# A change to a kernel

A Trainium2 kernel in Tile for eight cores. Each change is traced through the code before it is run; then its result is given, and at the end why.

## The inputs

From the reference program:

~~~python
kernel_name = 'mk_seq_preln_d1_jaxref_r8_05b1f2'
~~~

The reference program's inputs, by name, type and shape, before any split over the cores:

~~~text
L0_attn_x: bfloat16 [2, 2048, 256]
L0_attn_wq: bfloat16 [256, 256]
L0_attn_wk: bfloat16 [256, 256]
L0_attn_wv: bfloat16 [256, 256]
L0_attn_wo: bfloat16 [256, 256]
L0_attn_fq1_w: bfloat16 [16, 16]
L0_attn_fq1_b: bfloat16 [16]
L0_attn_fq2_w: bfloat16 [16, 16]
L0_attn_fq2_b: bfloat16 [16]
L0_attn_fk1_w: bfloat16 [16, 16]
L0_attn_fk1_b: bfloat16 [16]
L0_attn_fk2_w: bfloat16 [16, 16]
L0_attn_fk2_b: bfloat16 [16]
L0_attn_norm_w: bfloat16 [16]
L0_ffn_w_router: bfloat16 [256, 32]
L0_ffn_corr_bias: bfloat16 [32]
L0_ffn_gate_w: bfloat16 [32, 256, 176]
L0_ffn_up_w: bfloat16 [32, 256, 176]
L0_ffn_down_w: bfloat16 [32, 176, 256]
L0_ffn_sh_gate_w: bfloat16 [256, 352]
L0_ffn_sh_up_w: bfloat16 [256, 352]
L0_ffn_sh_down_w: bfloat16 [352, 256]
~~~

## The kernel

This version passes the check below.

~~~python
import numpy as np
import ml_dtypes
import concourse.bass as bass
import concourse.tile as tile
from concourse import mybir
from concourse.replica_groups import get_cc_xor_peer_info
BF = mybir.dt.bfloat16
F32 = mybir.dt.float32
ALU = mybir.AluOpType
ACTF = mybir.ActivationFunctionType
AX = mybir.AxisListType
GROUPS = [list(range(8))]
EPS = 1e-5
BIG = 1e30
NU = 96
WHY = "a one-hot selection of 0..31, or a sum bounded by the number of routed pairs"
BASE = 8
JL = 7
def input_shard_spec():
    return {"L0_attn_x": ("core_a", ("core_b", "hbm"), None)}
def _consts():
    p = np.arange(128)
    ident = np.eye(128)
    bm = (p[:, None] // 16 == p[None, :] // 16).astype(np.float64)
    caus = (p[:, None] <= p[None, :]).astype(np.float64)
    ec = (p[:, None] % 16 == np.arange(16)[None, :]).astype(np.float64)
    er = np.zeros((128, 128))
    er[:16] = ec.T
    cst = np.concatenate([ident, bm, caus, ec, er], axis=1).astype(ml_dtypes.bfloat16)
    tri = (p[:, None] < p[None, :]).astype(np.float64)
    isl = np.tile(np.arange(32), (128, 1)).astype(np.float64)
    cst2 = np.concatenate([tri, isl, np.tile(np.arange(512) - 256, (128, 1))], axis=1).astype(ml_dtypes.bfloat16)
    u = np.arange(NU)
    row = lambda a: np.tile(np.asarray(a, dtype=np.float64)[None, :], (128, 1))
    e32 = np.arange(32)
    par = np.stack([(p // 16) % 2 == 0, (p // 16) % 2 == 1], axis=1).astype(np.float32)
    cf = np.concatenate([
        row(u), row(32 * u + 1), row(p // 16),
        (p[:, None] < e32[None, :]).astype(np.float64), p[:, None].astype(np.float64), row(32 * np.arange(16)),
        row(31 - e32), 31.0 - p[:, None], np.ones((128, 1)), row(np.arange(8)), par,
        p[:, None] // 32 == np.arange(4)[None, :], p[:, None] + 128 * np.arange(4)[None, :] - 256], axis=1).astype(np.float32)
    coef = np.zeros((8, 128, 8, 128))
    for r in range(8):
        for s in range(8):
            if s // 4 == r // 4 and s < r:
                coef[r, :, s, :] = ident
    coef = coef.reshape(8 * 128, 8 * 128).astype(ml_dtypes.bfloat16)
    return cst, coef, cst2, cf
def kernel(tc, ins, outs):
    nc = tc.nc
    I = {k[3:]: v for k, v in ins.items()}
    out = outs[0]
    cst_np, coef_np, cst2_np, cf_np = _consts()
    cst_d = nc.inline_tensor(cst_np, name="cst")
    coef_d = nc.inline_tensor(coef_np, name="coef")
    cst2_d = nc.inline_tensor(cst2_np, name="cst2")
    cf_d = nc.inline_tensor(cf_np, name="cf")
    from contextlib import ExitStack
    with ExitStack() as es:
        wp = es.enter_context(tc.sbuf_pool(name="wp", bufs=1))
        es2 = ExitStack()
        wa = es2.enter_context(tc.sbuf_pool(name="wa", bufs=1))
        sp = es2.enter_context(tc.sbuf_pool(name="sp", bufs=3))
        ps = es.enter_context(tc.psum_pool(name="ps", bufs=6))
        pa = es.enter_context(tc.psum_pool(name="pa", bufs=2))
        def bank(dt=F32, pool=None):
            n = 512 if dt == F32 else 1024
            return ps.tile([128, n], dt, name="bank", tag="bank")
        x_sb = wa.tile([128, 4, 256], BF, name="x_sb")
        xv = I["attn_x"].rearrange("b (c p) d -> p (b c) d", p=128)
        fw = wa.tile([16, 4, 16], BF, name="fw")
        bv = wa.tile([16, 4], BF, name="bv")
        bvn = wa.tile([16, 1], BF, name="bvn")
        cst = wp.tile([128, 528], BF, name="cst_sb")
        W = {n: wa.tile([128, 2, 256], BF, name=n) for n in ("wk", "wq", "wv", "wo")}
        ld = lambda eng, n: eng.dma_start(out=W[n][:], in_=I["attn_" + n].rearrange("(g p) h -> p g h", p=128))
        ldf = lambda eng, i, n: eng.dma_start(out=fw[:, i, :], in_=I["attn_" + n][:, :])
        ldb = lambda eng, i, n: eng.dma_start(out=bv[:, i : i + 1], in_=I["attn_" + n].rearrange("(p o) -> p o", o=1))
        nc.sync.dma_start(out=x_sb[:, 0:2, :], in_=xv[:, 0:2, :])
        nc.scalar.dma_start(out=x_sb[:, 2:4, :], in_=xv[:, 2:4, :])
        ldf(nc.sync, 2, "fk1_w")
        ldf(nc.sync, 3, "fk2_w")
        nc.scalar.dma_start(out=cst[:], in_=cst_d[:, :])
        ld(nc.sync, "wk")
        ld(nc.sync, "wv")
        for i_, n_ in enumerate(("fk1_b", "fk2_b", "fq1_b", "fq2_b")):
            ldb(nc.gpsimd, i_, n_)
        ldf(nc.gpsimd, 0, "fq1_w")
        ldf(nc.gpsimd, 1, "fq2_w")
        nc.gpsimd.dma_start(out=bvn[:], in_=I["attn_norm_w"].rearrange("(p o) -> p o", o=1))
        ld(nc.sync, "wq")
        cf = wp.tile([128, cf_np.shape[1]], F32, name="cf_sb")
        nc.sync.dma_start(out=cf[:], in_=cf_d[:, :])
        pid = nc.sync.partition_id()
        coef = wa.tile([128, 8, 128], BF, name="coef_sb")
        nc.sync.dma_start(out=coef[:].rearrange("p s f -> p (s f)"), in_=coef_d[bass.ds(pid * 128, 128), :])
        ld(nc.sync, "wo")
        ident, bm, caus, ecol = cst[:, 0:128], cst[:, 128:256], cst[:, 256:384], cst[:, 384:400]
        erep = cst[0:16, 400:528]
        wr = wa.tile([128, 2, 32], BF, name="wr")
        nc.sync.dma_start(out=wr[:], in_=I["ffn_w_router"].rearrange("(p i) e -> p i e", i=2))
        cb = wa.tile([128, 32], BF, name="cb")
        nc.sync.dma_start(out=cb[:], in_=I["ffn_corr_bias"].rearrange("(o e) -> o e", o=1).broadcast_to([128, 32]))
        cst2 = wp.tile([128, 672], BF, name="cst2_sb")
        nc.sync.dma_start(out=cst2[:], in_=cst2_d[:, :])
        tri, isl, itok = cst2[:, 0:128], cst2[:, 128:160], cst2[:, 160:672]
        o_ = 0
        CF = {}
        for k_, w_ in (("iu", NU), ("u32", NU), ("p16", 128), ("lt", 32), ("ecol", 1), ("k32", 16), ("tier", 32), ("tiec", 1), ("one", 1), ("r8", 8), ("par", 2), ("m4", 4), ("tv", 4)):
            CF[k_] = cf[:, o_ : o_ + w_]
            o_ += w_
        GU = wp.tile([128, 32, 2, 2, 176], BF, name="GU")
        shg = wp.tile([128, 2, 352], BF, name="shg")
        shu = wp.tile([128, 2, 352], BF, name="shu")
        shd = wp.tile([128, 3, 256], BF, name="shd")
        def ld_gu(g, q):
            n = "ffn_up_w" if g else "ffn_gate_w"
            nc.sync.dma_start(out=GU[:, q * 8 : q * 8 + 8, g].rearrange("p e i m -> p e (i m)"),
                              in_=I[n][q * 8 : q * 8 + 8].rearrange("e (p i) m -> p e (i m)", i=2))
        def ld_shared():
            nc.sync.dma_start(out=shg[:], in_=I["ffn_sh_gate_w"].rearrange("(p i) m -> p i m", i=2))
            nc.sync.dma_start(out=shu[:], in_=I["ffn_sh_up_w"].rearrange("(p i) m -> p i m", i=2))
            nc.sync.dma_start(out=shd[:, 0:2, :], in_=I["ffn_sh_down_w"][0:256, :].rearrange("(j p) h -> p j h", p=128))
            nc.sync.dma_start(out=shd[0:96, 2, :], in_=I["ffn_sh_down_w"][256:352, :])
        for q in range(2):
            ld_gu(0, q)
        keep = wp.tile([128, 512], BF, name="keep")
        nc.vector.memset(keep[:], 0.0)
        epst = wp.tile([128, 2], F32, name="epst")
        nc.vector.memset(epst[:, 0:1], EPS)
        nc.vector.memset(epst[:, 1:2], 16 * EPS)
        zz = wp.tile([1, 512], BF, name="zz")
        nc.vector.memset(zz[:], 0.0)
        ones = wp.tile([128, 128], BF, name="ones")
        nc.vector.memset(ones[:], 1.0)
        warm = wp.tile([128, 2], F32, name="warm")
        nc.scalar.activation(warm[:, 0:1], epst[:, 0:1], ACTF.Sqrt)
        def rsq(o, a, k, n, scale=1.0):
            t = sp.tile([128, n], F32, name=f"rsqt{n}")
            nc.scalar.activation(t[:], a, ACTF.Sqrt, bias=epst[:, k : k + 1], scale=scale)
            nc.vector.reciprocal(o, t[:])
            return t
        def zero(t, n=512):
            nc.tensor.matmul(t, lhsT=zz[:, 0:128], rhs=zz[:, 0:n], start=True, stop=False, skip_group_check=True)
        def fill(p, n):
            if p.dtype == BF:
                for _ in range(n // 128):
                    nc.tensor.transpose(p[:, 0:128], keep[:, 0:128], keep[:, 0:128])
                return
            while n > 0:
                w = min(n, 512)
                nc.tensor.matmul(p[:, 0:w], lhsT=keep[:, 0:128], rhs=keep[:, 0:w], start=True, stop=True)
                n -= w
        def mm(o, l, r, start=True, stop=True, acc=False):
            if acc:
                nc.tensor.matmul(o, lhsT=l, rhs=r, start=False, stop=False, skip_group_check=True)
            else:
                nc.tensor.matmul(o, lhsT=l, rhs=r, start=start, stop=stop)
        PE, ACT, DVE, POOL, SP = (mybir.EngineType.PE, mybir.EngineType.Activation, mybir.EngineType.DVE, mybir.EngineType.Pool, mybir.EngineType.SP)
        manual = ExitStack()
        manual.enter_context(tc.manual_schedule(engines={PE, ACT, DVE, POOL}))
        mv = wa.tile([128, 4, 2], F32, name="mv")
        rs1 = wa.tile([128, 4], F32, name="rs1")
        nm1 = wa.tile([128, 4], F32, name="nm1")
        st1 = wa.tile([128, 4, 6], F32, name="st1")
        fwr = [wa.tile([16, 2, 8, 16], BF, name=f"fwr{i}") for i in range(2)]
        bd = [wa.tile([128, 2, 128], BF, name=f"bd{i}") for i in range(2)]
        Wk = [wa.tile([128, 2, 2, 128], BF, name=f"Wk{i}") for i in range(2)]
        Wq = [wa.tile([128, 2, 2, 128], BF, name=f"Wq{i}") for i in range(2)]
        Wv = wa.tile([128, 2, 256], BF, name="Wv")
        Wo = wa.tile([128, 2, 256], BF, name="Wo")
        xnT = [wa.tile([128, 512], BF, name=f"xnT{i}") for i in range(2)]
        bc = wa.tile([128, 4], F32, name="bc")
        bcn = wa.tile([128, 1], F32, name="bcn")
        csum = wa.tile([128, 32], F32, name="csum")
        def fwrep(w):
            nc.vector.tensor_copy(fwr[w][:], fw[:, 2 * w : 2 * w + 2, :].unsqueeze(2).broadcast_to([16, 2, 8, 16]))
        FB = [1024, 4096]
        def bdmm(w):
            pb = bank()
            fill(pb, FB[w])
            for i in range(2):
                mm(pb[:, i * 128 : (i + 1) * 128], fwr[w][:, i].rearrange("p h f -> p (h f)"), erep)
            return pb
        def bdmul(w, pb):
            nc.vector.tensor_mul(bd[w][:], pb[:, 0:256].rearrange("p (i f) -> p i f", i=2), bm.unsqueeze(1).broadcast_to([128, 2, 128]))
        def composite(n, dst, w, i):
            pt = bank()
            for g in range(2):
                mm(pt[:, g * 256 : (g + 1) * 256], W[n][:, g, i * 128 : (i + 1) * 128], bd[w][:].rearrange("p a f -> p (a f)"))
            return pt
        def transposeW(n):
            pv = bank(BF)
            fill(pv, 512 if n == "wv" else 0)
            for i in range(2):
                for g in range(2):
                    nc.tensor.transpose(pv[:, i * 256 + g * 128 : i * 256 + (g + 1) * 128], W[n][:, g, i * 128 : (i + 1) * 128], ident)
            return pv
        flat4 = lambda t: t[:].rearrange("p a b f -> p (a b f)")
        for c in range(4):
            nc.vector.bn_stats(st1[:, c, :], x_sb[:, c, :])
        fwrep(1)
        pbk = bdmm(1)
        for c in range(4):
            nc.vector.bn_aggr(mv[:, c, :], st1[:, c, :])
        t_ = sp.tile([128, 4], F32, name="rsqt4")
        nc.scalar.activation(t_[:], mv[:, :, 1], ACTF.Sqrt, bias=epst[:, 0:1])
        bdmul(1, pbk)
        pv = transposeW("wv")
        nc.vector.reciprocal(rs1[:], t_[:])
        nc.vector.scalar_tensor_tensor(nm1[:], mv[:, :, 0], -1.0, rs1[:], ALU.mult, ALU.mult)
        ck = [composite("wk", Wk, 1, i) for i in range(2)]
        ptx = [bank(BF) for _ in range(2)]
        xns = [sp.tile([128, 256], BF, name="xn", bufs=4) for _ in range(4)]
        for c in range(3):
            nc.vector.tensor_scalar(xns[c][:], x_sb[:, c, :], mv[:, c, 0:1], rs1[:, c : c + 1], ALU.subtract, ALU.mult)
        nc.scalar.activation(xns[3][:], x_sb[:, 3, :], ACTF.Identity, bias=nm1[:, 3:4], scale=rs1[:, 3:4])
        for c in range(4):
            for i in range(2):
                nc.tensor.transpose(ptx[i][:, c * 128 : (c + 1) * 128], xns[c][:, i * 128 : (i + 1) * 128], ident)
        nc.scalar.copy(flat4(Wk[0]), ck[0][:])
        nc.vector.tensor_copy(flat4(Wk[1]), ck[1][:])
        nc.scalar.copy(xnT[0][:], ptx[0][:, 0:512])
        nc.vector.tensor_copy(xnT[1][:], ptx[1][:, 0:512])
        pb2 = bank()
        mm(pb2[:, 0:4], erep, bv[:])
        nc.vector.tensor_copy(bc[:], pb2[:, 0:4])
        fwrep(0)
        pbq = bdmm(0)
        bdmul(0, pbq)
        def pmm(Wx, b, a):
            p = bank()
            for i in range(2):
                mm(p[:], Wx[i][:, b, a, :], xnT[i][:], start=(i == 0), stop=(i == 1))
            return p
        def pact(p, i1):
            t1 = sp.tile([128, 512], F32, name="t1")
            nc.scalar.activation(t1[:], p[:], ACTF.Identity, bias=bc[:, i1 : i1 + 1])
            return t1
        def pmul(p, t1, i2, name):
            r = wa.tile([128, 512], BF, name=name)
            nc.vector.scalar_tensor_tensor(r[:], p[:], bc[:, i2 : i2 + 1], t1[:], ALU.add, ALU.mult)
            return r
        def parity(b):
            for e in range(2):
                t = wa.tile([128, 512], BF, name=f"kP{b}{e}")
                nc.vector.tensor_scalar_mul(t[:], kT[b][:], CF["par"][:, e : e + 1])
                kP[b][e] = t
        kT, kP = [], [[None] * 2, [None] * 2]
        ktm = wa.tile([128, 2, 4, 128], BF, name="ktm")
        vtm = wa.tile([128, 4, 256], BF, name="vtm")
        tot = wa.tile([128, 2, 128], BF, name="tot")
        mine = wa.tile([128, 32], BF, name="mine")
        def vproj(h):
            p = bank()
            for k in range(2):
                c = h * 2 + k
                for i in range(2):
                    mm(p[:, k * 256 : (k + 1) * 256], xnT[i][:, c * 128 : (c + 1) * 128], Wv[:, i, :], start=(i == 0), stop=(i == 1))
            nc.scalar.copy(vtm[:, 2 * h : 2 * h + 2, :].rearrange("p c f -> p (c f)"), p[:])
        def ktrans(b):
            pk = bank(BF)
            for c in range(4):
                nc.tensor.transpose(pk[:, c * 128 : (c + 1) * 128], kT[b][:, c * 128 : (c + 1) * 128], ident)
            nc.vector.tensor_copy(ktm[:, b].rearrange("p c f -> p (c f)"), pk[:, 0:512])
        def ptotal(b):
            pt = bank()
            for c in range(4):
                mm(pt[:, 0:128], vtm[:, c, b * 128 : (b + 1) * 128], ktm[:, b, c, :], start=(c == 0), stop=(c == 3))
            nc.vector.tensor_mul(tot[:, b, :], pt[:, 0:128], bm)
        p0 = pmm(Wk, 0, 0)
        ta = pact(p0, 0)
        cq = [composite("wq", Wq, 0, 0)]
        p1 = pmm(Wk, 0, 1)
        nc.scalar.copy(flat4(Wq[0]), cq[0][:])
        cq.append(composite("wq", Wq, 0, 1))
        kT.append(pmul(p1, ta, 1, "kT0"))
        p0 = pmm(Wk, 1, 0)
        nc.scalar.copy(flat4(Wq[1]), cq[1][:])
        tb = pact(p0, 0)
        p1 = pmm(Wk, 1, 1)
        kT.append(pmul(p1, tb, 1, "kT1"))
        qT = []
        p0 = pmm(Wq, 0, 0)
        ta = pact(p0, 2)
        p1 = pmm(Wq, 0, 1)
        parity(0)
        qT.append(pmul(p1, ta, 3, "qT0"))
        nc.scalar.copy(Wv[:].rearrange("p i f -> p (i f)"), pv[:, 0:512])
        p0 = pmm(Wq, 1, 0)
        ta = pact(p0, 2)
        p1 = pmm(Wq, 1, 1)
        parity(1)
        qT.append(pmul(p1, ta, 3, "qT1"))
        vproj(0)
        ktrans(0)
        vproj(1)
        ktrans(1)
        oacc = [pa.tile([128, 512], F32, name="oacc", tag="acc") for _ in range(2)]
        oc = lambda c: oacc[c // 2][:, (c % 2) * 256 : (c % 2 + 1) * 256]
        sms = [[] for _ in range(4)]
        for t in oacc:
            zero(t[:])
        def att_s(c):
            cs = slice(c * 128, (c + 1) * 128)
            bks = [bank() for _ in range(4)]
            fill(bks[0], (0, 0, 512, 1024)[c])
            for b in range(2):
                for e in range(2):
                    for rg in range(4):
                        rsl = slice(rg * 32, rg * 32 + 32)
                        k4 = b * 2 + e
                        mm(bks[rg][:, k4 * 128 : (k4 + 1) * 128], kP[b][e][rsl, cs], qT[b][rsl, cs])
            return bks
        def att_e(c, bks):
            for rg in range(4):
                bk = bks[rg]
                sm = sp.tile([128, 4, 128], BF, name="sm", bufs=12)
                if rg % 2 == 0:
                    nc.vector.tensor_mul(sm[:], bk[:].rearrange("p (k f) -> p k f", k=4), caus.unsqueeze(1).broadcast_to([128, 4, 128]))
                else:
                    s0 = sp.tile([128, 4, 128], BF, name="s0", bufs=6)
                    nc.scalar.copy(s0[:].rearrange("p k f -> p (k f)"), bk[:])
                    nc.gpsimd.affine_select(out=sm[:], in_=s0[:], pattern=[[0, 4], [1, 128]], compare_op=ALU.is_ge, fill=0.0, base=0, channel_multiplier=-1)
                sms[c].append(sm)
        def att_o(c):
            cs = slice(c * 128, (c + 1) * 128)
            o = oc(c)
            for b in range(2):
                if c > 0:
                    mm(o[:, b * 128 : (b + 1) * 128], qT[b][:, cs], pre[b][:, c - 1, :], acc=True)
            for rg in (0, 2, 1, 3):
                for b in range(2):
                    for e in range(2):
                        h = b * 8 + rg * 2 + e
                        mm(o[:, h * 16 : (h + 1) * 16], sms[c][rg][:, b * 2 + e, :], vtm[:, c, h * 16 : (h + 1) * 16], acc=True)
        def att_x(c):
            cs = slice(c * 128, (c + 1) * 128)
            for b in range(2):
                mm(oc(c)[:, b * 128 : (b + 1) * 128], qT[b][:, cs], cross[:, b, :], acc=True)
        x2T = wp.tile([128, 2, 512], BF, name="x2T")
        x2b = wp.tile([128, 4, 256], BF, name="x2b")
        comb = wp.tile([128, 4, 32], BF, name="comb")
        msk = wp.tile([128, 4, 32], BF, name="msk")
        r2 = wa.tile([128, 4], F32, name="r2")
        rh2 = wa.tile([128, 4], F32, name="rh2")
        nm2 = wa.tile([128, 4], F32, name="nm2")
        nmu = wa.tile([128, 4], F32, name="nmu")
        mv2 = wa.tile([128, 4, 2], F32, name="mv2")
        sc = wa.tile([128, 4, 32], F32, name="sc")
        on = wa.tile([128, 4, 256], BF, name="on")
        hl = wa.tile([128, 2, 4, 256], BF, name="hl")
        hlT = wa.tile([128, 2, 2, 512], BF, name="hlT")
        accs = []
        def accv(c):
            return accs[c // 2][:, (c % 2) * 256 : (c % 2 + 1) * 256]
        ss = [wa.tile([128, 32], F32, name=f"ss{i}") for i in range(2)]
        rr = [wa.tile([128, 32], F32, name=f"rr{i}") for i in range(2)]
        rt = [wa.tile([128, 32], F32, name=f"rt{i}") for i in range(2)]
        def post_a1(hf):
            sq = sp.tile([128, 512], F32, name="sq")
            nc.scalar.activation(sq[:], oacc[hf][:], ACTF.Square)
            if hf == 0:
                nc.vector.tensor_copy(bcn[:], pb3[:, 0:1])
                nc.vector.tensor_copy(csum[:], pb3[:, 32:64])
            nc.vector.reduce_sum(ss[hf][:], sq[:].rearrange("p (h e) -> p h e", e=16), axis=AX.X)
        def post_a15(hf):
            nc.scalar.activation(rt[hf][:], ss[hf][:], ACTF.Sqrt, bias=epst[:, 1:2], scale=1.0 / 16)
        def post_a2(hf):
            nc.vector.reciprocal(rr[hf][:], rt[hf][:])
            nc.vector.tensor_mul(on[:, 2 * hf : 2 * hf + 2, :].rearrange("p c (h e) -> p (c h) e", e=16), oacc[hf][:].rearrange("p (h e) -> p h e", e=16),
                                 rr[hf][:].unsqueeze(2).broadcast_to([128, 32, 16]))
        def post_b1(hf):
            pt = bank(BF)
            fill(pt, (1024, 512)[hf])
            for k in range(4):
                nc.tensor.transpose(pt[:, k * 128 : (k + 1) * 128], on[:, 2 * hf + k // 2, (k % 2) * 128 : (k % 2 + 1) * 128], ident)
            onT = sp.tile([128, 2, 2, 128], BF, name="onT")
            nc.scalar.copy(onT[:].rearrange("p c b t -> p (c b t)"), pt[:, 0:512])
            return onT
        def post_b2(hf, onT):
            a = pa.tile([128, 512], F32, name="acc", tag="acc")
            fill(a, (256, 256)[hf])
            accs.append(a)
            nc.tensor.matmul(a[:], lhsT=ident, rhs=x_sb[:, 2 * hf : 2 * hf + 2, :].rearrange("p c d -> p (c d)"), start=True, stop=False, skip_group_check=True)
            for k in range(2):
                for b in range(2):
                    mm(a[:, k * 256 : (k + 1) * 256], onT[:, k, b, :], Wo[:, b, :], acc=True)
        flat2 = lambda t: t.rearrange("p c d -> p (c d)")
        def post_hi(hf):
            nc.scalar.copy(flat2(hl[:, 0, 2 * hf : 2 * hf + 2, :]), accs[hf][:])
        def post_lo(hf):
            nc.vector.tensor_tensor(flat2(hl[:, 1, 2 * hf : 2 * hf + 2, :]), accs[hf][:], flat2(hl[:, 0, 2 * hf : 2 * hf + 2, :]), ALU.subtract)
        def post_t(hf, q, cp):
            hs = slice(hf * 256, hf * 256 + 256)
            pf = bank(BF)
            fill(pf, 512 if hf == 0 else 0)
            for i in range(2):
                for k in range(2):
                    nc.tensor.transpose(pf[:, (i * 2 + k) * 128 : (i * 2 + k + 1) * 128], hl[:, q, 2 * hf + k, i:256:2], ident)
            cp(hlT[:, q, :, hs], pf[:, 0:512].rearrange("p (i t) -> p i t", i=2))
        def post_stats(hf):
            hs = slice(2 * hf, 2 * hf + 2)
            st = sp.tile([128, 2, 6], F32, name="st")
            for k in range(2):
                nc.vector.bn_stats(st[:, k, :], accv(2 * hf + k))
            for k in range(2):
                nc.vector.bn_aggr(mv2[:, 2 * hf + k, :], st[:, k, :])
            nc.vector.tensor_scalar_mul(nmu[:, hs], mv2[:, hs, 0], -1.0)
        def post_sq2(hf):
            hs = slice(2 * hf, 2 * hf + 2)
            t = sp.tile([128, 2], F32, name="rsqt2")
            nc.scalar.activation(t[:], mv2[:, hs, 1], ACTF.Sqrt, bias=epst[:, 0:1])
            return t
        def post_r2(hf, t):
            hs = slice(2 * hf, 2 * hf + 2)
            nc.vector.reciprocal(r2[:, hs], t[:])
            nc.vector.tensor_scalar_mul(rh2[:, hs], r2[:, hs], 0.5)
            nc.vector.tensor_mul(nm2[:, hs], nmu[:, hs], r2[:, hs])
        def post_router(hf):
            pl = bank()
            fill(pl, 512 * hf)
            for k in range(2):
                c = 2 * hf + k
                for q in range(2):
                    for i in range(2):
                        mm(pl[:, k * 32 : (k + 1) * 32], hlT[:, q, i, c * 128 : (c + 1) * 128], wr[:, i, :], start=(q + i == 0), stop=(q + i == 2))
            return pl
        def post_logit(hf, pl):
            lg = sp.tile([128, 2, 32], F32, name="lg")
            th = sp.tile([128, 2, 32], F32, name="th")
            for k in range(2):
                c = 2 * hf + k
                nc.vector.scalar_tensor_tensor(lg[:, k, :], csum[:], nmu[:, c : c + 1], pl[:, k * 32 : (k + 1) * 32], ALU.mult, ALU.add)
                nc.scalar.activation(th[:, k, :], lg[:, k, :], ACTF.Tanh, scale=rh2[:, c : c + 1])
            return th
        def post_x2(hf, k):
            c = 2 * hf + k
            nc.scalar.activation(x2b[:, c, :], accv(c), ACTF.Identity, bias=nm2[:, c : c + 1], scale=r2[:, c : c + 1])
        def post_x2T(hf):
            hs = slice(hf * 256, hf * 256 + 256)
            pf = bank(BF)
            fill(pf, (1536, 1536)[hf])
            for i in range(2):
                for k in range(2):
                    nc.tensor.transpose(pf[:, (i * 2 + k) * 128 : (i * 2 + k + 1) * 128], x2b[:, 2 * hf + k, i:256:2], ident)
            nc.scalar.copy(x2T[:, :, hs], pf[:, 0:512].rearrange("p (i t) -> p i t", i=2))
        def post_f(hf, th):
            hs = slice(2 * hf, 2 * hf + 2)
            scf = sc[:, hs, :].rearrange("p c e -> p (c e)")
            nc.vector.tensor_scalar(scf, th[:].rearrange("p c e -> p (c e)"), 0.5, 0.5, ALU.mult, ALU.add)
            yield
            sf = sp.tile([128, 2, 32], F32, name="sf")
            nc.vector.tensor_add(sf[:], sc[:, hs, :], cb[:].unsqueeze(1).broadcast_to([128, 2, 32]))
            yield
            s4 = sf[:].rearrange("p c (g t a) -> p (c g) t a", t=2, a=2)
            mx = sp.tile([128, 16, 2], F32, name="mx")
            mn = sp.tile([128, 16, 2], F32, name="mn")
            nc.vector.tensor_max(mx[:], s4[:, :, :, 0], s4[:, :, :, 1])
            yield
            nc.vector.tensor_tensor(mn[:], s4[:, :, :, 0], s4[:, :, :, 1], ALU.min)
            a1 = sp.tile([128, 16], F32, name="a1")
            a2 = sp.tile([128, 16], F32, name="a2")
            a3 = sp.tile([128, 16], F32, name="a3")
            gs = sp.tile([128, 16], F32, name="gs")
            nc.vector.tensor_tensor(a2[:], mx[:, :, 0], mx[:, :, 1], ALU.min)
            yield
            nc.vector.tensor_max(a3[:], mn[:, :, 0], mn[:, :, 1])
            nc.vector.tensor_max(a1[:], mx[:, :, 0], mx[:, :, 1])
            yield
            nc.vector.tensor_max(a2[:], a2[:], a3[:])
            nc.vector.tensor_add(gs[:], a1[:], a2[:])
            yield
            g8 = sp.tile([128, 2, 8], F32, name="g8")
            gm = sp.tile([128, 16], F32, name="gm")
            m8 = sp.tile([128, 2, 8], F32, name="m8")
            ms = sp.tile([128, 16, 4], F32, name="ms")
            for k in range(2):
                nc.vector.max(g8[:, k, :], gs[:, k * 8 : k * 8 + 8])
            yield
            nc.vector.tensor_tensor(gm[:].rearrange("p (c g) -> p c g", c=2), gs[:].rearrange("p (c g) -> p c g", c=2),
                                    g8[:, :, 3:4].broadcast_to([128, 2, 8]), ALU.is_lt)
            yield
            nc.vector.scalar_tensor_tensor(ms[:], gm[:].unsqueeze(2).broadcast_to([128, 16, 4]), -BIG, sf[:].rearrange("p c (g k) -> p (c g) k", k=4), ALU.mult, ALU.add)
            msf = ms[:].rearrange("p (c g) k -> p c (g k)", c=2)
            for k in range(2):
                nc.vector.max(m8[:, k, :], msf[:, k, :])
            yield
            nc.vector.tensor_tensor(msk[:, hs, :], msf, m8[:, :, 5:6].broadcast_to([128, 2, 32]), ALU.is_ge)
            yield
            nc.vector.tensor_mul(comb[:, hs, :], msk[:, hs, :], sc[:, hs, :])
        V, A = nc.vector.tensor_copy, nc.scalar.copy
        for b in range(2):
            ptotal(b)
        b0 = att_s(0)
        pst = bank()
        for b in range(2):
            mm(pst[:, b * 16 : (b + 1) * 16], tot[:, b, :], ecol)
        nc.scalar.copy(mine[:], pst[:, 0:32])
        every = wa.tile([128, 8, 32], BF, name="every")
        with tc.collective(replica_groups=GROUPS, shared_outs=[every[:]], sems=1) as cc:
            (recv,) = cc.sems
            cc.remote_dma_broadcast_einops(every[:], mine[:], remote_sem=recv, repeat="R p f -> S p R f")
            att_e(0, b0)
            att_e(1, att_s(1))
            cc.wait_inc(recv, 16, acquire=[every[:]])
        gsc = wa.tile([128, 8], BF, name="gsc")
        gate_i = nc.sync.dma_start(out=gsc[:], in_=every[:, :, 0])
        with tc.issue_after(gate_i.ins if hasattr(gate_i, "ins") else gate_i):
            ld_shared()
            for q in range(2, 4):
                ld_gu(0, q)
            for q in range(4):
                ld_gu(1, q)
        pre = []
        for b in range(2):
            p = bank()
            for c in range(3):
                for k in range(c + 1):
                    mm(p[:, c * 128 : (c + 1) * 128], ktm[:, b, k, :], vtm[:, k, b * 128 : (b + 1) * 128], start=(k == 0), stop=(k == c))
            t = wa.tile([128, 3, 128], BF, name=f"pre{b}")
            nc.vector.tensor_mul(t[:], p[:, 0:384].rearrange("p (c f) -> p c f", c=3), bm.unsqueeze(1).broadcast_to([128, 3, 128]))
            pre.append(t)
        cross = wa.tile([128, 2, 128], BF, name="cross")
        att_e(2, att_s(2))
        att_o(0)
        pc = bank()
        for s in range(8):
            mm(pc[:, 0:32], coef[:, s, :], every[:, s, :], start=(s == 0), stop=(s == 7))
        nc.vector.tensor_mul(cross[:].rearrange("p b (h e) -> p b h e", e=16), pc[:, 0:32].rearrange("p (b e) -> p b e", e=16).unsqueeze(2).broadcast_to([128, 2, 8, 16]),
                             bm.rearrange("p (h e) -> p h e", e=16).unsqueeze(1).broadcast_to([128, 2, 8, 16]))
        att_e(3, att_s(3))
        att_o(1)
        att_x(0)
        att_x(1)
        po = transposeW("wo")
        pb3 = bank()
        mm(pb3[:, 0:1], erep, bvn[:])
        for i in range(2):
            mm(pb3[:, 32:64], ones[:], wr[:, i, :], start=(i == 0), stop=(i == 1))
        post_a1(0)
        nc.scalar.activation(Wo[:].rearrange("p i f -> p (i f)"), po[:, 0:512], ACTF.Copy, scale=bcn[:, 0:1])
        post_a15(0)
        fill(bank(), 512)
        att_o(2)
        att_x(2)
        att_o(3)
        att_x(3)
        post_a2(0)
        post_a1(1)
        onT0 = post_b1(0)
        post_a15(1)
        post_b2(0, onT0)
        post_a2(1)
        post_hi(0)
        onT1 = post_b1(1)
        post_stats(0)
        post_t(0, 0, A)
        t0_ = post_sq2(0)
        post_lo(0)
        post_b2(1, onT1)
        post_stats(1)
        post_hi(1)
        t1_ = post_sq2(1)
        post_t(0, 1, V)
        post_lo(1)
        nc.scalar.activation(warm[:, 1:2], t1_[:, 0:1], ACTF.Silu)
        post_t(1, 0, V)
        pl0 = post_router(0)
        post_r2(0, t0_)
        post_r2(1, t1_)
        th0 = post_logit(0, pl0)
        post_x2(0, 0)
        post_t(1, 1, V)
        pl1 = post_router(1)
        gens = [post_f(0, th0)]
        next(gens[0])
        next(gens[0])
        th1 = post_logit(1, pl1)
        next(gens[0])
        next(gens[0])
        post_x2(0, 1)
        post_x2(1, 0)
        post_x2(1, 1)
        post_x2T(0)
        post_x2T(1)
        gens.append(post_f(1, th1))
        done = [False, False]
        while not all(done):
            for i in range(2):
                if not done[i]:
                    done[i] = next(gens[i], "end") == "end"
        manual.close()
        es2.close()
        sp = es.enter_context(tc.sbuf_pool(name="mp", bufs=3))
        PE, ACT, DVE, POOL, SP = (mybir.EngineType.PE, mybir.EngineType.Activation, mybir.EngineType.DVE, mybir.EngineType.Pool, mybir.EngineType.SP)
        OGU = wp.tile([128, 2, 2, 8, 176], BF, name="OGU")
        OD = wp.tile([128, 11, 256], BF, name="OD")
        regs = wp.tile([1, 12], mybir.dt.int32, name="regs")
        regj = wp.tile([1, 3, NU], mybir.dt.int32, name="regj")
        MT = wp.tile([32, 512], F32, name="MT")
        CT = wp.tile([32, 512], BF, name="CT")
        Coct = wp.tile([128, 512], BF, name="Coct")
        Wr = wp.tile([128, 4, NU], BF, name="Wr")
        Cu = wp.tile([128, 4, NU, 2], BF, name="Cu")
        hcs = []
        def shared_gate(j):
            m = 128 if j < 2 else 96
            pg = bank()
            for i in range(2):
                mm(pg[0:m, :], shg[:, i, j * 128 : j * 128 + m], x2T[:, i, :], start=(i == 0), stop=(i == 1))
            sl = sp.tile([128, 512], BF, name="sls", tag="sls")
            nc.scalar.activation(sl[0:m], pg[0:m, :], ACTF.Silu)
            return sl
        def shared_up(j):
            m = 128 if j < 2 else 96
            pu = bank()
            for i in range(2):
                mm(pu[0:m, :], shu[:, i, j * 128 : j * 128 + m], x2T[:, i, :], start=(i == 0), stop=(i == 1))
            return pu
        def shared_h(j, g):
            m = 128 if j < 2 else 96
            hc = sp.tile([128, 512], BF, name="hcs", tag="hcs")
            nc.vector.tensor_mul(hc[0:m], g[0][0:m, :], g[1][0:m])
            hcs.append(hc)
        def shared_down(j):
            m = 128 if j < 2 else 96
            for c in range(4):
                mm(accv(c), hcs[j][0:m, c * 128 : (c + 1) * 128], shd[0:m, j, :], acc=True)
        dv = I["ffn_down_w"].rearrange("e (a j) h -> e a (j h)", j=11)
        udv = I["ffn_down_w"].rearrange("e (p k) h -> e p (k h)", k=2)
        def loads(ap, engines, n):
            _, v = nc.values_load_multi_w_load_instructions(ap, engines=engines, min_val=0, max_val=31, skip_runtime_bounds_check_because=WHY)
            return v
        def octet_weights(h, copies):
            ev = loads(regs[0:1, 4 * h : 4 * h + 4], sorted({e for e, _ in copies} | {SP}, key=str), 4)
            for k in range(4):
                r = 4 * h + k
                copies[k][1](OGU[:, :, :, r, :], GU[:, bass.ds(ev[k], 1)].rearrange("p o g i m -> p (o g) i m"))
                nc.sync.dma_start(out=OD[r * 16 : r * 16 + 16].rearrange("p j h -> p (j h)"), in_=dv[bass.ds(ev[k], 1)].rearrange("o a f -> (o a) f"))
        small = lambda n, w=1: wp.tile([32, w], F32, name=n)
        with tc.manual_schedule(engines={PE}):
            full = ExitStack()
            full.enter_context(tc.manual_schedule(engines={ACT, DVE, POOL}))
            nc.gpsimd.tensor_copy(Cu[:, :, :, 1], CF["tv"].unsqueeze(2).broadcast_to([128, 4, NU]))
            pB, pA = bank(), bank()
            def counts():
                for c in range(4):
                    mm(pB[0:32, 0:32], ones[:, 0:32], msk[:, c, :], start=(c == 0), stop=(c == 3))
                for c in range(4):
                    mm(pB[0:32, 32:33], msk[:, c, :], ones[:, 0:1], start=(c == 0), stop=(c == 3))
                for c in range(4):
                    cs = slice(c * 128, (c + 1) * 128)
                    mm(pA[0:32, cs], msk[:, c, :], ident)
                    mm(pA[32:64, cs], comb[:, c, :], ident)
                    for cc in range(c + 1):
                        mm(pA[64:96, cs], msk[:, cc, :], tri if cc == c else ones[:], start=(cc == 0), stop=(cc == c))
            s0_ = shared_gate(0)
            g0 = (shared_up(0), s0_)
            counts()
            cnt, keyc, rank, un, ust, uen, b1 = [small(n) for n in ("cnt", "keyc", "rank", "un", "ust", "uen", "b1")]
            keyr, gt, nu16 = small("keyr", 32), small("gt", 32), small("nu16", 16)
            nc.vector.tensor_copy(cnt[:], pB[0:32, 32:33])
            nc.vector.scalar_tensor_tensor(keyr[:], pB[0:32, 0:32], 32.0, CF["tier"][0:32], ALU.mult, ALU.add)
            nc.vector.scalar_tensor_tensor(keyc[:], cnt[:], 32.0, CF["tiec"][0:32], ALU.mult, ALU.add)
            nc.vector.tensor_scalar(nu16[:], CF["k32"][0:32], cnt[:], 0.0, ALU.is_lt, ALU.add, accum_out=un[:])
            nc.vector.tensor_scalar(gt[:], keyr[:], keyc[:], 0.0, ALU.is_gt, ALU.add, accum_out=rank[:])
            nc.vector.scalar_tensor_tensor(un[:], rank[:], 7.5, un[:], ALU.is_gt, ALU.mult)
            nc.scalar.copy(MT[:], pA[0:32, :])
            nc.scalar.copy(CT[:], pA[32:64, :])
            s1_ = shared_gate(1)
            pC = bank()
            mm(pC[0:32, 0:1], CF["lt"][0:32], un[:])
            mm(pC[0:1, 1:2], CF["one"][0:32], un[:])
            sel = wp.tile([32, 8 + NU], F32, name="sel")
            uge = wp.tile([32, NU], F32, name="uge")
            nc.vector.tensor_scalar(sel[:, 0:8], CF["r8"][0:32], rank[:], None, ALU.is_equal)
            Prep = wp.tile([32, 128], BF, name="Prep")
            nc.vector.tensor_scalar(Prep[:], CF["p16"][0:32], rank[:], None, ALU.is_equal)
            nc.vector.tensor_copy(ust[:], pC[0:32, 0:1])
            V_, A_, P_ = (DVE, nc.vector.tensor_copy), (ACT, nc.scalar.copy), (POOL, nc.gpsimd.tensor_copy)
            g1 = (shared_up(1), s1_)
            mm(pC[0:1, 8:16], CF["ecol"][0:32], sel[:, 0:8])
            nc.scalar.copy(regs[:, 0:8], pC[0:1, 8:16])
            s2_ = shared_gate(2)
            nc.vector.tensor_scalar(uge[:], CF["iu"][0:32], ust[:], None, ALU.is_ge)
            nc.vector.tensor_add(uen[:], ust[:], un[:])
            nc.vector.tensor_scalar(b1[:], ust[:], 32.0, 1.0, ALU.mult, ALU.add)
            nc.vector.scalar_tensor_tensor(sel[:, 8:], CF["iu"][0:32], uen[:], uge[:], ALU.is_lt, ALU.mult)
            Usel = sel[:, 8:]
            Q1 = wp.tile([32, 512], F32, name="Q1")
            nc.vector.scalar_tensor_tensor(Q1[:], pA[64:96, :], b1[:], MT[:], ALU.add, ALU.mult)
            shared_h(0, g0)
            Uselb = wp.tile([32, NU], BF, name="Uselb")
            nc.scalar.copy(Uselb[:], Usel)
            mm(pC[0:1, 16 : 16 + NU], CF["ecol"][0:32], Usel)
            g2 = (shared_up(2), s2_)
            pw, pco, pcu = bank(), bank(), bank()
            for c in range(4):
                mm(pw[:, c * NU : (c + 1) * NU], Q1[:, c * 128 : (c + 1) * 128], Usel)
            mm(pco[:], Prep[:], CT[:])
            nc.scalar.copy(regj[:, 0, :], pC[0:1, 16 : 16 + NU])
            for c in range(4):
                mm(pcu[:, c * NU : (c + 1) * NU], CT[:, c * 128 : (c + 1) * 128], Uselb[:])
            nc.scalar.copy(regs[:, 8:9], pC[0:1, 1:2])
            octet_weights(0, [V_, P_, P_, A_])
            shared_h(1, g1)
            octet_weights(1, [V_, P_, V_, A_])
            nc.vector.tensor_tensor(Wr[:], pw[:, 0 : 4 * NU].rearrange("p (c u) -> p c u", c=4), CF["u32"].unsqueeze(1).broadcast_to([128, 4, NU]), ALU.subtract)
            nc.scalar.copy(Cu[:, :, :, 0], pcu[:, 0 : 4 * NU].rearrange("p (c u) -> p c u", c=4))
            ST = {}
            def stage(T, lo, hold=False):
                UG = sp.tile([128, 4, 704], BF, name="UG", tag="UG", bufs=3)
                UD = sp.tile([88, 4, 512], BF, name="UD", tag="UD", bufs=4)
                ev = loads(regj[0:1, 0, bass.ds(lo, 4)] if not isinstance(lo, int) else regj[0:1, 0, lo : lo + 4], [DVE, ACT, POOL, SP], 4)
                ucp = lambda j, cp: cp(UG[:, j : j + 1, :], GU[:, bass.ds(ev[j], 1)].rearrange("p o g i m -> p o (g i m)"))
                for j in range(4):
                    nc.sync.dma_start(out=UD[:, j, :], in_=udv[bass.ds(ev[j], 1)].rearrange("o p f -> (o p) f"))
                us = slice(lo, lo + 4) if isinstance(lo, int) else bass.ds(lo, 4)
                G = sp.tile([128, 4, 4, 32], BF, name="G", tag="G", bufs=2)
                nc.vector.tensor_tensor(G[:], Wr[:, :, us].unsqueeze(3).broadcast_to([128, 4, 4, 32]),
                                        isl.unsqueeze(1).unsqueeze(1).broadcast_to([128, 4, 4, 32]), ALU.is_equal)
                ucp(0, nc.vector.tensor_copy)
                ucp(1, nc.gpsimd.tensor_copy)
                if not hold:
                    ucp(2, nc.scalar.copy)
                ucp(3, nc.gpsimd.tensor_copy)
                ST[T] = dict(UG=UG, UD=UD, G=G, us=us)
                return lambda: ucp(2, nc.scalar.copy)
            def gather(T):
                d = ST[T]
                px = bank()
                for i in range(2):
                    for c in range(4):
                        mm(px[:, i * 128 : (i + 1) * 128], x2b[:, c, i:256:2], d["G"][:, c].rearrange("p u s -> p (u s)"), start=(c == 0), stop=(c == 3))
                xg = sp.tile([128, 2, 128], BF, name="xg", tag="xg")
                nc.vector.tensor_copy(xg[:].rearrange("p i s -> p (i s)"), px[:, 0:256])
                d["xg"] = xg
            def scat_t(T):
                d = ST[T]
                pt = bank()
                for c in range(4):
                    mm(pt[:, 0:8], d["G"][:, c].rearrange("p u s -> p (u s)"), Cu[:, c, d["us"], :].rearrange("p u k -> p (u k)"), start=(c == 0), stop=(c == 3))
                wt = sp.tile([128, 1], F32, name="wt", tag="wt")
                w4 = sp.tile([128, 4], F32, name="w4", tag="w4")
                nc.vector.scalar_tensor_tensor(w4[:], pt[:, 0:8:2], 1.0, CF["m4"], ALU.mult, ALU.mult, accum_out=wt[:, 0:1])
                GT = sp.tile([128, 512], BF, name="GT", tag="GT")
                nc.vector.tensor_scalar(GT[:], itok, pt[:, 1:2], wt[:, 0:1], ALU.is_equal, ALU.mult)
                d["GT"] = GT
            def gateup(T):
                d = ST[T]
                pgu = bank()
                for i in range(2):
                    for j in range(4):
                        js = slice(32 * j, 32 * j + 32)
                        mm(pgu[js, 0:352].rearrange("p (g m) -> p g m", g=2), d["xg"][:, i, js],
                           d["UG"][:, j].rearrange("p (g i m) -> p i g m", g=2, i=2)[:, i], start=(i == 0), stop=(i == 1))
                sl = sp.tile([128, 176], BF, name="slt", tag="slt")
                nc.scalar.activation(sl[:], pgu[:, 0:176], ACTF.Silu)
                hh = sp.tile([128, 176], BF, name="hh", tag="hh")
                nc.vector.tensor_mul(hh[:], pgu[:, 176:352], sl[:])
                d["hh"] = hh
            def htrans(T):
                d = ST[T]
                ph = bank(BF)
                for k in range(2):
                    nc.tensor.transpose(ph[0:88, k * 128 : (k + 1) * 128], d["hh"][:, k:176:2], ident)
                hT = sp.tile([88, 2, 128], BF, name="hT", tag="hT")
                nc.vector.tensor_copy(hT[:].rearrange("p k s -> p (k s)"), ph[0:88, 0:256])
                d["hT"] = hT
            def down(T):
                d = ST[T]
                py = bank()
                for k in range(2):
                    for j in range(4):
                        js = slice(32 * j, 32 * j + 32)
                        mm(py[js, 0:256], d["hT"][:, k, js], d["UD"][:, j, k * 256 : (k + 1) * 256], start=(k == 0), stop=(k == 1))
                yy = sp.tile([128, 256], BF, name="yy", tag="yy")
                nc.scalar.copy(yy[:], py[:, 0:256])
                d["yy"] = yy
            def scatter(T):
                d = ST[T]
                for c in range(4):
                    mm(accv(c), d["GT"][:, c * 128 : (c + 1) * 128], d["yy"][:], acc=True)
            def octet_gu(j, c0, ncn, hold=False):
                n = ncn * 128
                ts_ = slice(c0 * 128, c0 * 128 + n)
                gu = bank()
                for g in range(2):
                    for i in range(2):
                        mm(gu[:, g * n : (g + 1) * n], OGU[:, g, i].rearrange("p r m -> p (r m)")[:, j:1408:11], x2T[:, i, ts_], start=(i == 0), stop=(i == 1))
                sl = sp.tile([128, 256], BF, name="slo", tag="slo")
                nc.scalar.activation(sl[:, 0:n], gu[:, 0:n], ACTF.Silu)
                hc = sp.tile([128, 256], BF, name="hco", tag="hco")
                nc.vector.tensor_mul(hc[:, 0:n], gu[:, n : 2 * n], sl[:, 0:n])
                h2 = sp.tile([128, 256], BF, name="h2o", tag="h2o", bufs=10)
                fin_ = lambda: nc.vector.tensor_mul(h2[:, 0:n], hc[:, 0:n], Coct[:, ts_])
                if hold:
                    return h2, fin_
                fin_()
                return h2
            def octet_down(j, c0, ncn, h2):
                for t in range(ncn):
                    mm(accv(c0 + t), h2[:, t * 128 : (t + 1) * 128], OD[:, j, :], acc=True)
            todo = [(j, c0, 2) for j in range(JL) for c0 in (0, 2)]
            flight = []
            def ogu():
                if todo:
                    st = todo.pop(0)
                    flight.append((*st, octet_gu(*st)))
            def ogu2():
                hold = []
                for _ in range(2):
                    st = todo.pop(0)
                    h2, f = octet_gu(*st, hold=True)
                    flight.append((*st, h2))
                    hold.append(f)
                for f in hold:
                    f()
            def odn():
                if flight:
                    octet_down(*flight.pop(0))
            nc.scalar.copy(Coct[:], pco[:])
            act0 = stage(0, 0, hold=True)
            shared_down(0)
            ogu()
            shared_down(1)
            gather(0)
            scat_t(0)
            ogu()
            act0()
            shared_h(2, g2)
            act1 = stage(1, 4, hold=True)
            ogu2()
            shared_down(2)
            odn()
            odn()
            act2 = stage(2, 8, hold=True)
            act1()
            ogu2()
            odn()
            odn()
            act2()
            full.close()
            for T in range(BASE):
                odn()
                gateup(T)
                if T > 0:
                    down(T - 1)
                if T + 1 < BASE:
                    gather(T + 1)
                    scat_t(T + 1)
                if T == 0:
                    htrans(T)
                ogu()
                if 0 < T < BASE - 2:
                    stage(T + 2, 4 * T + 8)
                if T > 0:
                    htrans(T)
                    scatter(T - 1)
            late = [(j, c, 1) for c in range(4) for j in range(JL, 11)]
            fl = []
            def lgu():
                if late:
                    fl.append((late[0], octet_gu(*late.pop(0))))
            assert not todo
            lgu()
            down(BASE - 1)
            while flight:
                odn()
                lgu()
            lgu()
            scatter(BASE - 1)
        nun = nc.values_load(regs[0:1, 8:9], min_val=0, max_val=NU, skip_runtime_bounds_check_because=WHY)
        with tc.If(nun > BASE * 4):
            with tc.For_i(BASE * 4, nun, 4) as lo:
                stage("d", lo)
                gather("d")
                scat_t("d")
                gateup("d")
                htrans("d")
                down("d")
                scatter("d")
        fin = wp.tile([128, 4, 256], BF, name="fin")
        ov = out.rearrange("b (r c p) d -> p (b r) c d", p=128, c=4)
        segs = []
        with tc.manual_schedule(engines={PE}):
            for c in range(4):
                while fl and fl[0][0][1] == c:
                    st, h2 = fl.pop(0)
                    octet_down(*st, h2)
                    lgu()
                nc.scalar.copy(fin[:, c, :], accv(c))
                allo = wp.tile([128, 8, 256], BF, name=f"allo{c}")
                segs.append((c, 1, allo))
        peer = lambda k, r, node: get_cc_xor_peer_info(k, r, node_id_4=node)
        with tc.collective(replica_groups=GROUPS, shared_outs=[a[:] for _, _, a in segs], sems=len(segs)) as cc:
            for arm in tc.SwitchCoreId([POOL, SP]):
                r = arm.logical % 8
                if r:
                    to = peer(arm.logical, r, arm.node_id_4)
                    for sem, (c0, ncn, allo) in zip(cc.sems, segs):
                        cc.remote_dma(allo[:, r, :], fin[:, c0 : c0 + ncn, :].rearrange("p c d -> p (c d)"), remote_sem=sem,
                                      pid=to.peer_pid, routing_id=to.peer_routing_id, dma_engine_mask=to.peer_dma_mask)
                else:
                    cc.wait_entry_barrier(synchronizes=[a[:] for _, _, a in segs])
                    total = sum(bin(peer(arm.logical ^ q, q, arm.node_id_4).peer_dma_mask).count("1") for q in range(1, 8))
                    for sem, (c0, ncn, allo) in zip(cc.sems, segs):
                        nc.sync.dma_start(out=ov[:, 0, c0 : c0 + ncn, :], in_=fin[:, c0 : c0 + ncn, :])
                        cc.wait_inc(sem, total, acquire=[allo[:]])
                        for t in range(ncn):
                            nc.sync.dma_start(out=ov[:, 1:8, c0 + t, :], in_=allo[:, 1:8, t * 256 : (t + 1) * 256])
~~~

## The check

Each version is built for the chip and then run in the instruction-level simulator with its race detector on. The run must end, and the outputs must be finite and agree with the reference within bounds. A version can fail by a data race, a semaphore race, a deadlock, NaN or inf, wrong values, a read of memory that it has not written, or a refusal by the build. The simulator fills memory that was never written with NaN and refuses most reads of bytes that still belong to an earlier tile. Tile gives a tile its slot at its first write; tiles of one tag take their slots in the order in which the code first writes them, while other ready work may be reordered; a deadlock over slots is found when the kernel is built.

## Change 1, to the kernel above

~~~diff
--- before.py
+++ after.py
@@ -709,7 +709,7 @@
             nc.vector.tensor_tensor(Wr[:], pw[:, 0 : 4 * NU].rearrange("p (c u) -> p c u", c=4), CF["u32"].unsqueeze(1).broadcast_to([128, 4, NU]), ALU.subtract)
             nc.scalar.copy(Cu[:, :, :, 0], pcu[:, 0 : 4 * NU].rearrange("p (c u) -> p c u", c=4))
             ST = {}
-            def stage(T, lo, hold=False):
+            def stage(T, lo, hold=False, first=None, onehot=None):
                 UG = sp.tile([128, 4, 704], BF, name="UG", tag="UG", bufs=3)
                 UD = sp.tile([88, 4, 512], BF, name="UD", tag="UD", bufs=4)
                 ev = loads(regj[0:1, 0, bass.ds(lo, 4)] if not isinstance(lo, int) else regj[0:1, 0, lo : lo + 4], [DVE, ACT, POOL, SP], 4)
@@ -718,9 +718,9 @@
                     nc.sync.dma_start(out=UD[:, j, :], in_=udv[bass.ds(ev[j], 1)].rearrange("o p f -> (o p) f"))
                 us = slice(lo, lo + 4) if isinstance(lo, int) else bass.ds(lo, 4)
                 G = sp.tile([128, 4, 4, 32], BF, name="G", tag="G", bufs=2)
-                nc.vector.tensor_tensor(G[:], Wr[:, :, us].unsqueeze(3).broadcast_to([128, 4, 4, 32]),
+                (onehot or nc.vector).tensor_tensor(G[:], Wr[:, :, us].unsqueeze(3).broadcast_to([128, 4, 4, 32]),
                                         isl.unsqueeze(1).unsqueeze(1).broadcast_to([128, 4, 4, 32]), ALU.is_equal)
-                ucp(0, nc.vector.tensor_copy)
+                ucp(0, first or nc.vector.tensor_copy)
                 ucp(1, nc.gpsimd.tensor_copy)
                 if not hold:
                     ucp(2, nc.scalar.copy)
@@ -830,12 +830,12 @@
             ogu()
             act0()
             shared_h(2, g2)
-            act1 = stage(1, 4, hold=True)
+            act1 = stage(1, 4, hold=True, first=nc.gpsimd.tensor_copy)
             ogu2()
             shared_down(2)
             odn()
             odn()
-            act2 = stage(2, 8, hold=True)
+            act2 = stage(2, 8, hold=True, first=nc.scalar.copy, onehot=nc.gpsimd)
             act1()
             ogu2()
             odn()
~~~

### Trace

1. The diff, hunk by hunk.
 - `stage(T, lo, hold=False, first=None, onehot=None)`: two defaulted parameters; no tile changes.
 - `(onehot or nc.vector).tensor_tensor(G[:], ...)`: the engine writing G (tag "G", bufs=2) becomes a choice.
 - `ucp(0, first or nc.vector.tensor_copy)`: the engine writing UG[:, 0] (tag "UG", bufs=3) becomes a choice.
 - Stage 1: copy 0 moves to Pool.
 - Stage 2: copy 0 moves to ACT and the one-hot to Pool. Shapes, indices, pools and PSUM tiles stay.

2. Callers with defaults. `stage(0, 0, hold=True)`, `stage(T + 2, 4 * T + 8)` and `stage("d", lo)` pass neither name, so both `or` expressions give the vector engine. The loop calls run for T=1 to 5, that is stages 3 to 7 at lo=12 to 28. Only stages 1 and 2 differ.

3. Do the new engines hold the register index? `ucp` uses `bass.ds(ev[j], 1)`. The load names `[DVE, ACT, POOL, SP]`, so Pool has ev[0] for stage 1 and ACT has it for stage 2. DVE still loads values that it no longer uses in these two stages; an unused register value changes no memory. `regj[:, 0, :]` is written by `nc.scalar.copy(regj[:, 0, :], pC[0:1, 16 : 16 + NU])` before any stage.

4. Operands of the moved copies. UG[:, 0:1, :] is [128, 1, 704] BF and the source is one expert of GU, 2*2*176 = 704 elements, in SBUF. Pool already does this form for j=1 and 3, and ACT for j=2; only j differs. Neither touches PSUM. GU is loaded by `ld_gu` for both g and q 0 to 3, so the dependency reaches the same DMAs.

5. Is the one-hot legal on Pool? Wr is [128, 4, NU] BF in `wp`, isl is a slice of cst2 in SBUF, and G is BF in SBUF. The Trainium skill bars GpSimd from PSUM; Wr was already evacuated from pw by DVE. Each operand starts at partition 0 and has three free dims (4, 4, 32), with step-0 broadcasts. The skill names a GpSimd elementwise `tensor_tensor` and describes compare bodies on it, but does not list `is_equal` for that instruction. No printed line refuses it; some doubt remains about the build. The ordinary path computes in fp32, so bf16 values compare equal as they do on DVE, and the result is 0 or 1.

6. Does Pool read stale bytes from another Pool core? Wr's writer is DVE's subtract and isl's is a DMA, so both are cross-engine dependencies for which Tile makes waits. G's reads are PE matmuls in gather(2) and scat_t(2), again cross-engine. No Pool instruction reads a Pool result here.

7. Slots of G. First writes are G0 (DVE), G1 (DVE), G2 (Pool), G3 (DVE). G2 takes G0's slot, so Pool waits on gather(0) and scat_t(0). Both are written in the code before `stage(2, 8, ...)`, and PE is in manual order, so they sit ahead of anything that needs G2. Could Pool block their inputs? G0 comes from DVE, and Cu[..., 1] from Pool's first copy long before; Cu[..., 0] comes from ACT. So no cycle there. G3 at T=1 takes G1's slot; gather(1) and scat_t(1) are traced at T=0. That also closes.

8. Slots of UG. UG0 is first written by DVE, UG1 by Pool, UG2 by ACT: three slots, no wait. UG3, at T=1, reuses slot 0 after gateup(0), which is traced at T=0.

9. ACT order. Stage 2's copy 0 now precedes `act1()`. It waits only on GU, its register and a free slot. `act1()` then writes UG1[:, 2], and `act2()` comes after ogu2 and the odn calls. The SiLUs of the first ogu2 stand earlier on ACT, and the second ogu2's stand behind act1. Nothing that stage 2's copy needs is produced by a later ACT instruction.

10. Pool order. Stage 1 gives j=0, 1, 3; stage 2 gives G2, then j=1, 3. While G2 waits for scat_t(0), only stage 2's copies are held. scat_t(0) needs G0, Cu and a bank whose earlier readers are on DVE and ACT, not these Pool copies. gateup(1) and gateup(2) come later on PE.

11. UG columns. Stage 1: j=0, 1, 3 Pool, j=2 by act1. Stage 2: j=0 ACT, 1 and 3 Pool, 2 by act2. All four are written before gateup(1) and gateup(2), on disjoint columns.

12. DVE loses three instructions. Their outputs keep a writer under the same tile, so no wait goes missing. Any Pool and DVE port conflict costs time only.

13. Weighing. The riskiest new access is Pool's write of G2 over G0's slot, closed by gather(0) and scat_t(0) standing earlier on PE. The remaining doubt is a builder refusal of the compare on Pool, which no printed line supports. A pass is forecast.

Verdict before the run: it passes the check (chance of passing: 77 in 100).

### Result

The version was refused by the build.

~~~text
AssertionError: tensor_tensor on nc.gpsimd: is_equal with in0 dt.bfloat16, in1 dt.bfloat16 and out dt.bfloat16 has no Pool-engine datapath: with a floating-point out the Pool engine runs only pow, or add, subtract and mult on floating-point inputs (neuron-cc: NCC_IBIR766 "the Pool engine only supports pow/add/subtract/mult for float TensorTensor", or NCC_IXCG966 / NCC_IXCG083 when in0 is a 32- or 64-bit integer); use nc.vector.tensor_tensor
~~~

## Trying a fix

The message refuses an `is_equal` `tensor_tensor` on `nc.gpsimd` with in0, in1 and out all bfloat16: for a floating-point out, Pool runs only pow, or add, subtract and mult. Step 5 raised that doubt and left it open. The only such instruction is the one-hot into `G`, reading `Wr` and `isl`. `stage(0, ...)` and `stage(1, ...)` pass no `onehot`, so theirs stays on `nc.vector`; `onehot=nc.gpsimd` in `stage(2, 8, ...)` sets off the refusal. A repair can give that comparison an engine that has it, which is the one the message names and the other stages use. Dropping the argument at that call does this and keeps both moved weight copies. The kernel's other `is_equal` instructions are already on `nc.vector`.

~~~diff
--- before.py
+++ after.py
@@ -836,5 +836,5 @@
             odn()
             odn()
-            act2 = stage(2, 8, hold=True, first=nc.scalar.copy, onehot=nc.gpsimd)
+            act2 = stage(2, 8, hold=True, first=nc.scalar.copy)
             act1()
             ogu2()
~~~

Every `G` is again compared on `nc.vector`, as in the passing kernel, so the refused form is gone. The two moved copies use operand forms that Pool and ACT already run for other columns, with registers loaded on both engines. UG has 3 slots, so stages 0, 1 and 2 need no reuse, and the ACT copy ahead of `act1()` waits on no later ACT result. A second refusal hidden behind the first is the small remaining risk. Chance of passing: 95 in 100.

The patched version passed the check.

The run confirms that the build accepts the version and that both moved weight copies pass with the one-hot back on `nc.vector`; it was not run on a chip. The patch removes the refused instruction and gives the one-hot no order beyond the passing kernel's. It gives up the one-hot's move to Pool. `stage` keeps the `onehot` parameter, which no call passes now, so a later call could bring the refusal back.

## Why change 1 failed

The deciding rule comes from the build's message: Pool's floating-point `tensor_tensor` has a short list of operations, and a compare is not among them. What protected these lines before the change was that `stage` named `nc.vector` for the one-hot outright, whatever its caller. The choice `(onehot or nc.vector)` opened the way to Pool, and one call took it.

On a chip. The build refuses this version, so no program exists and nothing reaches a chip.

The trace in hindsight. Step 5 reached the deciding instruction and left it open: "No printed line refuses it; some doubt remains about the build." It had raised a doubt about `is_equal` on this instruction, then treated the absence of a refusal as permission. Its support, that the Trainium skill "describes compare bodies on it", concerns loops of custom Q7 kernels (compare → select), not the ALU operations allowed in a built-in `tensor_tensor`. The skill's example for that instruction is an add.

The printed code gave a warning: the kernel's only Pool compare is inside `affine_select`, and every `ALU.is_equal`, `is_lt` or `is_ge` in an elementwise call is on `nc.vector`. That is a hint and no proof; the message gives the rule itself.

Step 5's claim about fp32 results is moot, because the instruction never built. Step 13 inherited the error by ranking G2's slot above operation legality. The trace named no second fault, and the patched version showed none in the check. Steps 3, 4 and 11, on the moved copies, hold.

To carry over. When a change moves a `tensor_tensor` to Pool, check the ALU operation together with the input and output dtypes, besides checking that operands are in SBUF. For a floating-point output a compare such as `is_equal` is refused, and only pow, or add, subtract and mult on floating-point inputs, are accepted.
